# A change to a kernel

A Trainium2 kernel in raw Bass. Each change is traced through the code before it is run; then its result is given, and at the end why.

## The inputs

From the reference program:

~~~python
kernel_name = 'mk_gnn_resnorm_d4_gnn_r32_6cab62'
~~~

The reference program's inputs, by name, type and shape:

~~~text
x: float32 [3125, 16]
src: int32 [103125]
dst: int32 [103125]
edge_attr_16: float32 [103125, 16]
edge_type_8: int32 [103125]
edge_type_90: int32 [103125]
edge_weight: float32 [103125]
L0_gnn_weight: float32 [16]
L0_gnn_self_loop_weight: float32 []
L1_gnn_W_l: float32 [16, 16]
L1_gnn_b_l: float32 [16]
L1_gnn_W_r: float32 [16, 16]
L2_gnn_edge_emb: float32 [8, 256]
L2_gnn_w_ih: float32 [48, 16]
L2_gnn_w_hh: float32 [48, 16]
L2_gnn_b_ih: float32 [48]
L2_gnn_b_hh: float32 [48]
L3_gnn_Ws: float32 [16, 16]
L3_gnn_Wa: float32 [1, 48]
L3_gnn_weight: float32 [30, 16, 16]
L3_gnn_w_comp: float32 [90, 30]
~~~

## The kernel

This version passes the check below. Parts that the changes do not touch are left out, as marked.

~~~python
import concourse.bass as bass
from concourse import mybir
from contextlib import ExitStack
NODES, EDGES, D = 3125, 103125, 16
P = 128
HI = -(-NODES // P)
GROUPS = 5
BLOCKS = HI // GROUPS
SPAN = BLOCKS * P
PADDED = HI * P
TILES = -(-EDGES // P)
WHOLE = EDGES // P
LAST = EDGES - WHOLE * P
T = 13
BATCHES = TILES // T
TURNS = BATCHES // 2
TYPES, RELS, BASES = 8, 90, 30
PARTS = 3
ROW3 = D + 1
CUT = 30
STAGES = 8
ROW_GROUPS, GROUP_ROWS = 4, 32
QUADS = -(-HI // ROW_GROUPS)
EPS = 1e-5
ROUND = float(3 << 22)
GD = GROUPS * D
DUOS = (T + 1) // 2
W = 8
SLOTS = T * W
PAIR = HI * W
BAND = P + W
STEP2 = -(-NODES * 2 * P * T // EDGES)
STEP1 = STEP2 // 2
MARGIN = (P - STEP1) // 2
SPREAD = MARGIN + PADDED + 1
PICKING = (0, 2, 3)
BY_DMA = {0: (4, 5), 2: (4, 5), 3: (6, 6)}
PICKS = {n: [T - k for k in by_slot] for n, by_slot in BY_DMA.items()}
PICKED = max(max(n) for n in PICKS.values())
TYPED = max(PICKS[3])
PICK_BANKS = {0: 3, 2: 2, 3: 2}
PICK_BUFFERS = {0: 2, 2: 2, 3: 1}
PICK_STEP = {0: 128, 2: 86, 3: 86}
SLOT_BANK = {0: 6, 1: 6, 2: 4, 3: 6}
TURN_BANK, WINDOW_BANK = 6, 7
TURN_AT = {2: 128, 3: 256}
COL_GROUPS, GROUP_COLS = 4, 32
HALF = 5
OUT_COLS = [PARTS * D, PARTS * D + 1, D, 2 * D]
FAR_COLS = [PARTS * D, PARTS * D + 1, PARTS * D, PARTS * 2 * D]
FAR_STRIDE = [256, 256, 256, 512]
FAR_BANKS = [3, 3, 3, 5]
GANGS = [(0, 5), (5, 9), (9, 13)]
class Steps:
    def __init__(self, sem):
        self.sem, self.base, self.at, self.turn = sem, 0, 0, None
    def mark(self, ins):
        ins.then_inc(self.sem, 1)
        self.at += 1
    def value(self):
        return self.base + self.at + (0 if self.turn is None else self.turn)
class Room:
    def __init__(self, region, size):
        self.region, self.size, self.at = region, size, 0
    def cut(self, n, dt=None, wide=1):
        lo, self.at = self.at, self.at + n * wide
        assert self.at <= self.size, (self.at, self.size)
        piece = self.region[:, lo:self.at]
        return piece if dt is None else piece.bitcast(dt)
def gnn_kernel(nc, a, tables, out):
    fp32, bf16, fp16, i32 = mybir.dt.float32, mybir.dt.bfloat16, mybir.dt.float16, mybir.dt.int32
    ALU, ACT, AX = mybir.AluOpType, mybir.ActivationFunctionType, mybir.AxisListType
    assert BATCHES * T == TILES and TURNS * 2 == BATCHES and BLOCKS * GROUPS == HI
    with ExitStack() as ctx:
        def sb(name, shape, dt=fp32):
            return ctx.enter_context(nc.sbuf_tensor(name, shape, dt))
        def sem(name):
            return ctx.enter_context(nc.semaphore(name))
        def sems(name, layers=range(4)):
            return {layer: sem(f"{name}{layer}") for layer in layers}
        rows0, rows3 = sb("row_number", [P, TILES]), sb("row3_number", [P, TILES])
# ... lines 82 to 107 left out
        band_room.at = 0
# ... lines 109 to 113 left out
        slots_wide_room.at = 0
        type_all = slots_wide_room.cut(2 * TYPED * P, fp16).rearrange("p (q e) -> p q e", q=2)
        type_lookup = slots_wide_room.cut(2 * TYPED * P).rearrange("p (q e) -> p q e", q=2)
        scored8 = sb("scored8", [P, 2, T, 2 * W])
        slots_scored = sb("slots_scored", [D, T * 2 * W])
        ROOM = max(2 * (GROUPS + 1) * PICKED * P, 4 * DUOS * (P + PAIR) + 2 * (HI * SLOTS + P - SLOTS))
        region = sb("room", [P, ROOM], bf16)
        room = Room(region, ROOM)
        lookup = room.cut(2 * GROUPS * PICKED * P).rearrange("p (q j e) -> p q j e", q=2, j=GROUPS)
        code_all = room.cut(2 * PICKED * P, fp16).rearrange("p (q e) -> p q e", q=2)
        kept_lookup = region[:, ROOM - 2 * GROUPS * TYPED * P:ROOM].rearrange("p (q j e) -> p q j e", q=2, j=GROUPS)
        room = Room(region, ROOM)
        edge_onehot = room.cut(4 * DUOS * (P + PAIR)).rearrange("p (q u c t) -> p q u c t", q=2, u=DUOS, t=2)
        tall = room.cut(2 * (HI * SLOTS + P - SLOTS)).rearrange("p (q c) -> p q c", q=2)
        room = Room(region, ROOM)
        edge_i = {n: room.cut(2 * TILES, i32) for n in ("dst", "src", "type8", "type90", "first", "start")}
        starts = edge_i["start"]
# ... lines 131 to 202 left out
        psum = ctx.enter_context(nc.psum_tensor("psum", [P, 8, 512], fp32))
# ... lines 204 to 219 left out
        codesT_part = sem("codesT_part")
        codes_saved = [sem(f"codes_saved{k}") for k in range(2)]
        filled = sem("filled")
# ... lines 223 to 236 left out
        rows_saved = {1: sem("rows1_saved"), 2: sem("rows2_saved")}
        table3_saved = [sem(f"table3_saved{s}") for s in range(STAGES)]
        stored = sem("stored")
        sums_ready = sem("sums_ready")
        sums_taken = sem("sums_taken")
        spread_ready = sem("spread_ready")
        code_all_ready = {layer: [sem(f"code_all_ready{layer}_{q}") for q in range(2)] for layer in PICKING}
        lookup_saved = [sem(f"lookup_saved_{q}") for q in range(2)]
        lookup_loaded = [sem(f"lookup_loaded_{q}") for q in range(2)]
        gathered = {layer: [sem(f"gathered{layer}_{q}") for q in range(2)] for layer in PICKING}
        pool_turn, pe_turn = sem("pool_turn"), sem("pe_turn")
        ring_ready = sems("ring_ready", PICKING)
        lookup_ready = sems("lookup_ready", PICKING)
        picked = sems("picked", PICKING)
        picked_taken = sems("picked_taken", PICKING)
        reduced = sems("reduced", PICKING)
        rows_taken = sems("rows_taken", PICKING)
        part1_ready = sems("part1_ready", (0, 2))
        rest_ready = sems("rest_ready", (0,))
        part2_ready = sems("part2_ready", (0, 2))
        moving_ready = sems("moving_ready", PICKING)
        onehot_ready = sems("onehot_ready", (0, 3))
# ... lines 259 to 286 left out
        def by_group(t):
            return t.rearrange("p (a j) d -> p j a d", j=BLOCKS)
        def far_sums(layer):
            return flat[:, 0:BLOCKS * FAR_STRIDE[layer]].rearrange("p (j c) -> p j c", j=BLOCKS)
        def far_part(layer, lo):
            c = FAR_COLS[layer]
            return far_sums(layer)[:, :, 0:GROUPS * c].rearrange("p j (a c) -> p j a c", a=GROUPS)[:, :, :, lo:lo + D]
        XPOSE = -(-HI // 4)
        GATES = -(-HI // 8)
# ... lines 296 to 300 left out
        def bank(name):
            return psum[:, 5 + fill_no[name] % 3, :]
        def picked_rows(layer, q):
            at, n, step = 512 * PICK_BANKS[layer] * (q % PICK_BUFFERS[layer]), PICKS[layer][q], PICK_STEP[layer]
            return flat[:, at:at + n * step].rearrange("p (t c) -> p t c", t=n)[:, :, 0:GD]
        matrices = flat[:, 1024:1024 + TYPED * D * D]
        def gang_sums(slot, n):
            return flat[:, 1536 * slot:1536 * slot + 256 * n].rearrange("p (t c) -> p t c", t=n)[:, :, 0:PAIR]
        def turned(c):
            return flat[:, 0:5 * 512].rearrange("p (b c) -> p b c", b=5)[:, :, 0:5 * c].rearrange("p b (h c) -> p b h c", h=5)
        def band_of(q, t):
            return band[:, q, t * P:(t + 1) * P]
        def four(g):
            return range(4 * g, min(4 * g + 4, HI))
        def staged(h, c):
            g, k = h // ROW_GROUPS, h % ROW_GROUPS
            in_group = (len(four(g)) + 1 - k % 2) // 2
            return 6 * g + c * in_group + k // 2 + 1
        def quad(n):
            return psum[:, 4 * (n % 2):4 * (n % 2) + 4, 0:CUT * ROW3]
        block = ctx.enter_context(nc.Block())
        @block.sync
        def _(sp):
            def load_edges(tile, name, s, width=1):
                sp.dma_start(tile[:, 0:WHOLE * width], a[name]).then_inc(s, 16)
                sp.dma_start(tile[0:LAST, WHOLE * width:TILES * width], a[name + "_tail"]).then_inc(s, 16)
            sp.wait_ge(cleared, 1)
            load_edges(edge_i["dst"], "dst", loaded["dst"])
            sp.dma_start(edge_i["first"], a["first"].partition_broadcast(P)).then_inc(loaded["first"], 16)
            load_edges(edge_i["src"], "src", loaded["src"])
            for t in range(T):
                sp.dma_start(slot_first[t * W:(t + 1) * W, :], a["first_by_tile"][t, :].partition_broadcast(W)).then_inc(loaded["first"], 16)
            load_edges(edge_i["type8"], "edge_type_8", loaded["types"])
            load_edges(edge_i["type90"], "edge_type_90", loaded["types"])
# ... lines 335 to 352 left out
            def save_codes(k):
                sp.wait_ge(codesT_part, 2 * (k + 1))
                codes = tables["codes"][k * TILES * P:(k + 1) * TILES * P].rearrange("(t p) -> t p", p=P)
                sp.dma_start(codes[0:whole * P, :].rearrange("(c t) p -> t c p", t=P), codesT[:, k, 0:whole, :]).then_inc(codes_saved[k], 16)
                sp.dma_start(codes[whole * P:TILES, :], codesT[0:TILES - whole * P, k, whole, :]).then_inc(codes_saved[k], 16)
            save_codes(0)
            sp.wait_ge(codes_saved[0], 32)
            sp.wait_ge(far_ready, 1)
            is_far = sp.alloc_register("is_far_sp")
            sp.reg_load(is_far, far[0:1, 0:1])
            def send(layer, b, q):
                n = PICKS[layer][q] * P
                at = b * (T * P) + BY_DMA[layer][q] * P
                sp.dma_start(code_all[:, q, 0:n], tables["codes"][bass.ds(at, n)].partition_broadcast(P)).then_inc(code_all_ready[layer][q], 16)
            def send_types(b, q):
                n = TYPED * P
                at = b * (T * P) + (BY_DMA[3][q] + TILES) * P
                sp.dma_start(type_all[:, q, 0:n], tables["codes"][bass.ds(at, n)].partition_broadcast(P)).then_inc(code_all_ready[3][q], 16)
            def kept(b):
                return tables["lookups"][bass.ds(b * P, P), :].rearrange("p (j e) -> p j e", j=GROUPS)
            def keep_lookup(b, q):
                n = PICKS[2][q] * P
                sp.wait_ge(lookup_ready[2], b + 1)
                sp.dma_start(kept(b), lookup[:, q, :, n - TYPED * P:n]).then_inc(lookup_saved[q], 16)
            def load_lookup(b, q):
                sp.dma_start(kept_lookup[:, q], kept(b)).then_inc(lookup_loaded[q], 16)
            def send_first(layer):
                send(layer, 0, 0)
                send(layer, 1, 1)
            def send_rest(layer):
                with sp.Fori(0, TURNS - 1) as i:
                    for q in range(2):
                        if layer == 2:
                            keep_lookup(i * 2 + q, q)
                        else:
                            sp.wait_ge(lookup_ready[layer], i * 2 + (q + 1))
                        send(layer, i * 2 + 2 + q, q)
                if layer == 2:
                    for q in range(2):
                        keep_lookup(BATCHES - 2 + q, q)
            def load_first():
                for q in range(2):
                    sp.wait_ge(lookup_saved[q], 16 * TURNS)
                for q in range(2):
                    load_lookup(q, q)
                    send_types(q, q)
            def load_rest():
                with sp.Fori(0, TURNS - 1) as i:
                    for q in range(2):
                        sp.wait_ge(picked[3], i * 2 + (q + 1))
                        load_lookup(i * 2 + 2 + q, q)
                        sp.wait_ge(lookup_ready[3], i * 2 + (q + 1))
                        send_types(i * 2 + 2 + q, q)
            sp.wait_ge(edges_ready, 1)
            with sp.If_eq(is_far, 0):
                send_first(0)
            load_edges(attr[:].rearrange("p t d -> p (t d)"), "edge_attr_16", loaded["attr"], D)
            save_codes(1)
            with sp.If_eq(is_far, 0):
                send_rest(0)
            sp.wait_ge(wrel_out, 1)
            sp.dma_start(tables["wrel"].rearrange("(i r o) -> r i o", i=D, r=RELS),
                         wrel_rows[:].rearrange("r (i o) -> r i o", i=D)).then_inc(wrel_saved, 16)
            sp.wait_ge(wrel_saved, 16)
            sp.dma_start(wrel_by_rel[:], tables["wrel"].rearrange("(r c) -> r c", r=RELS)).then_inc(by_rel_loaded, 16)
            sp.wait_ge(cat_ready, 1)
            sp.dma_start(tables["rows1"].rearrange("(h p) d -> p h d", p=P), x).then_inc(rows_saved[1], 16)
            sp.wait_ge(cat_ready, 2)
            for k in range(ROW_GROUPS):
                sp.dma_start(wrel[GROUP_ROWS * k:GROUP_ROWS * k + D, :, 0:D],
                             tables["wrel"].rearrange("(r i o) -> i r o", r=RELS, i=D)).then_inc(wrel_loaded, 16)
            sp.wait_ge(cat_ready, 3)
            sp.dma_start(tables["rows2"].rearrange("(h p) d -> p h d", p=P), x).then_inc(rows_saved[2], 16)
            with sp.If_eq(is_far, 0):
                send_first(2)
                send_rest(2)
            sp.wait_ge(codes_saved[1], 32)
            sp.wait_ge(cat_ready, 5)
            with sp.If_eq(is_far, 0):
                load_first()
            rows3_table = tables["rows3"].rearrange("(h p r) d -> h p (r d)", p=P, r=RELS)
            for h in range(HI):
                sp.wait_ge(staged_act if h % 2 == 0 else staged_dve, staged(h, 2))
                sp.dma_start(rows3_table[h], table3[:, h % STAGES, :]).then_inc(table3_saved[h % STAGES], 16)
            with sp.If_eq(is_far, 0):
# ... lines 438 to 443 left out
        def _(pool):
# ... lines 445 to 454 left out
            def link(ins):
                steps.mark(ins)
                pool.wait_ge(steps.sem, steps.value())
            G = nc.gpsimd
# ... lines 459 to 461 left out
            def table_of(layer):
                return (a["x"], tables["rows1"], tables["rows2"], tables["rows3"])[layer]
            def gather(layer):
                width = ROW3 if layer == 3 else D
                with pool.Fori(0, TURNS) as i:
                    for q in range(2):
# ... lines 468 to 472 left out
                        for t in range(BY_DMA[layer][q]):
                            nc.gpsimd.indirect_dma_start(
                                rows[:, q, t, 0:width], None, table_of(layer),
                                bass.IndirectOffsetOnAxis(row_ring[:, q, t:t + 1], 0)).then_inc(gathered[layer][q], 16)
            def far_gather(layer):
                width = ROW3 if layer == 3 else D
                with pool.Fori(0, TILES) as i:
                    pool.wait_ge(far_index_ready, i + (layer * TILES + 1))
                    pool.sem_inc(pool_turn, 1)
                    nc.gpsimd.indirect_dma_start(
                        far_row[:, 0:width], None, table_of(layer),
                        bass.IndirectOffsetOnAxis(far_index[:, 0:1], 0)).then_inc(far_gathered[layer], 16)
            def score_attributes():
                pool.wait_ge(scores_w_ready, 1)
                pool.wait_ge(loaded["attr"], 32)
                for k in range(0, TILES, TILES // 13):
                    some = attr[:, k:k + TILES // 13, :]
                    link(G.tensor_tensor(some, some, score_wide[:, 1, :].unsqueeze(1).to_broadcast([P, TILES // 13, D]), ALU.mult))
                    n = D // 2
                    while n > 1:
                        link(G.tensor_tensor(some[:, :, 0:n], some[:, :, 0:n], some[:, :, n:2 * n], ALU.add))
                        n //= 2
                    G.tensor_tensor(attr_score[:, k:k + TILES // 13], some[:, :, 0], some[:, :, 1], ALU.add).then_inc(attr_scored, 1)
# ... lines 496 to 512 left out
        def _(act):
            def evacuate(name, dst, src, done, value):
                act.wait_ge(filled, fill_no[name] + 1)
                nc.scalar.copy(dst, src).then_inc(done, 1)
                act.wait_ge(done, value)
                act.sem_inc(emptied[fill_no[name] % 3], 1)
            def transpose_out(step, n, base):
                for g in range(XPOSE):
                    c = 128 * len(four(g))
                    evacuate(f"{step}_xpose{g}", catT[0:n, 512 * g:512 * g + c],
                             bank(f"{step}_xpose{g}")[0:n, 0:c], catT_ready, base + g + 1)
            def picking(layer):
# ... lines 525 to 531 left out
                def fill(b, q):
                    nc.scalar.copy(row_ring[:, q, 0:by_dma[q]], numbers[:, bass.ds(b * T, by_dma[q])]).then_inc(ring_ready[layer], 1)
                def take_slots(b, q):
                    act.wait_ge(scattered[layer], b + 3)
                    act.wait_ge(window_ready[layer], b + 1)
                    if layer == 0:
                        nc.scalar.copy(slots[:, q, 0:PARTS * D], psum[0:SLOTS, SLOT_BANK[0], 0:PARTS * D]).then_inc(slots_out[layer], 1)
                    if layer == 2:
                        at = 512 * SLOT_BANK[2]
                        nc.scalar.copy(slots_typed[0:PARTS * D, :].rearrange("c (y t w) -> c t y w", y=TYPES, w=W),
                                       flat[0:PARTS * D, at:at + T * TYPES * W].rearrange("c (t y w) -> c t y w", t=T, w=W)).then_inc(slots_out[layer], 1)
                    if layer == 3:
                        nc.scalar.copy(slots_scored[:].rearrange("d (k t w) -> d t k w", k=2, w=W),
                                       psum[0:D, SLOT_BANK[3], 0:T * 2 * W].rearrange("d (t k w) -> d t k w", t=T, w=W)).then_inc(slots_out[layer], 1)
                def take_mixed(b):
                    act.wait_ge(slots_mixed_ready, b + 1)
                    nc.scalar.copy(slots_mixed[:], psum[:, TURN_BANK, 0:SLOTS]).then_inc(mixed_out, 1)
                def take_turned(b, q):
                    if layer == 2:
                        take_mixed(b)
                    act.wait_ge(slots_turned[layer], b + 1)
                    act.wait_ge(window_ready[layer], b + 1)
                    nc.scalar.copy(slots[:, q, 0:OUT_COLS[layer]],
                                   psum[0:SLOTS, TURN_BANK, TURN_AT[layer]:TURN_AT[layer] + OUT_COLS[layer]]).then_inc(turned_out[layer], 1)
                def body(b, q, turn, following, before):
                    par = parts[:, q, :].rearrange("p (t k d) -> p t k d", t=T, k=PARTS)
                    act.wait_ge(gathered[layer][q], turn * (16 * by_dma[q]) + 16 * by_dma[q])
                    act.wait_ge(scattered[layer], b + 1)
                    if layer == 3:
                        nc.scalar.copy(msg[:, q, 0:by_dma[q], :], rows[:, q, 0:by_dma[q], 0:D]).then_inc(rows_copied, 1)
                        nc.scalar.copy(scored8[:, q, :, 0:W], onehot8[:, bass.ds(b * T, T), :]).then_inc(onehot_ready[layer], 1)
                    if following:
                        fill(b + 2, q)
                    if layer == 0:
                        act.wait_ge(rows_taken[layer], b + 3)
                        nc.scalar.copy(par[:, :, 0, :], msg[:, q, :, :]).then_inc(part1_ready[layer], 1)
                        nc.scalar.copy(band[:, q, :].rearrange("p (t c) -> p t c", c=BAND)[:, :, 0:W],
                                       onehot8[:, bass.ds(b * T, T), :]).then_inc(onehot_ready[layer], 1)
                        act.wait_ge(rest_ready[layer], b + 1)
                        nc.scalar.copy(par[:, :, 1, :], rest[:]).then_inc(part2_ready[layer], 1)
# ... lines 572 to 594 left out
            def counting():
                act.sem_inc(slots_out[1], 1)
                act.sem_inc(gang_out, 2)
                def take_gang(b, q, k):
                    lo, hi = GANGS[k]
                    act.wait_ge(gang_filled, b * 3 + (k + 7))
                    act.wait_ge(scattered[1], b + 1)
                    nc.scalar.copy(tall[:, q, 0:HI * SLOTS].rearrange("p (h t w) -> p t h w", h=HI, w=W)[:, lo:hi],
                                   gang_sums((q + k) % 2, hi - lo).rearrange("p t (h w) -> p t h w", w=W)).then_inc(gang_out, 1)
                def take_slots(b, q):
                    act.wait_ge(scattered[1], b + 3)
                    act.wait_ge(window_ready[1], b + 1)
                    nc.scalar.copy(slots[:, q, 0:OUT_COLS[1]], psum[0:SLOTS, SLOT_BANK[1], 0:OUT_COLS[1]]).then_inc(slots_out[1], 1)
                def body(b, q, before):
                    take_gang(b, q, 0)
                    if before:
                        take_slots(b - 1, 1 - q)
                    take_gang(b, q, 1)
                    take_gang(b, q, 2)
                body(0, 0, False)
                body(1, 1, True)
                with act.Fori(0, TURNS - 1) as i:
                    for q in range(2):
                        body(i * 2 + (2 + q), q, True)
                take_slots(BATCHES - 1, 1)
            def feed(layer):
                with act.If_eq(is_far, 0):
                    if layer in PICKING:
                        picking(layer)
                    else:
                        counting()
            def root(k):
                act.wait_ge(var_ready, k)
                nc.scalar.activation(var[:], var[:], ACT.Sqrt, bias=eps[:], scale=1.0 / D).then_inc(std_ready, 1)
            evacuate("wrel", wrel_rows[:], bank("wrel")[0:RELS, 0:D * D], wrel_out, 1)
            def codes_out(k):
                last, n = TILES % P, -(-TILES // P) - 5
                evacuate(f"codes{k}_0", codesT[:, k, 0:4, :].rearrange("t c p -> t (c p)"), bank(f"codes{k}_0"), codesT_part, 2 * k + 1)
                b = bank(f"codes{k}_1")
                act.wait_ge(filled, fill_no[f"codes{k}_1"] + 1)
                nc.scalar.copy(codesT[:, k, 4:4 + n, :].rearrange("t c p -> t (c p)"), b[:, 0:n * P])
                nc.scalar.copy(codesT[0:last, k, 4 + n, :], b[0:last, n * P:(n + 1) * P]).then_inc(codesT_part, 1)
                act.wait_ge(codesT_part, 2 * k + 2)
                act.sem_inc(emptied[fill_no[f"codes{k}_1"] % 3], 1)
# ... lines 639 to 673 left out
        def _(dve):
            step = Steps(dve_step)
            def link(ins):
                step.mark(ins)
                dve.wait_ge(step.sem, step.value())
            V = nc.vector
# ... lines 680 to 715 left out
            def whole_of(quotient, size):
                link(V.tensor_scalar(quotient, rows0[:], 1.0 / size, -(size - 1) / (2.0 * size), ALU.mult, ALU.add))
                link(V.tensor_scalar(quotient, quotient, ROUND, -ROUND, ALU.add, ALU.add))
# ... lines 719 to 730 left out
            def empty(name, ins_of):
                dve.wait_ge(filled, fill_no[name] + 1)
                link(ins_of(bank(name)))
                dve.sem_inc(emptied[fill_no[name] % 3], 1)
# ... lines 735 to 739 left out
            def by_batch(t):
                return t.rearrange("p (b t) -> p b t", t=T)
# ... lines 742 to 765 left out
            def near_link(ins):
                near.mark(ins)
                dve.wait_ge(near.sem, near.value())
            def tiles_of(b, lo=0, hi=T):
                return bass.ds(b * T + lo, hi - lo)
            def make_window(layer, b, q):
                dve.wait_ge(window_ready[layer], b + 1)
                V.tensor_scalar(win[:, q, :], count[0:SLOTS, 0:P], slot_code[:, bass.ds(b, 1)], None,
                                ALU.is_equal).then_inc(win_ready[layer], 1)
            def add_window(layer, b, q, turn):
                dve.wait_ge(window_ready[layer], b + 3)
                at, c = bass.ds(turn * STEP2 + q * STEP1, P), OUT_COLS[layer]
                V.tensor_tensor(spread[0:c, at], spread[0:c, at], psum[0:c, WINDOW_BANK, 0:P],
                                ALU.add).then_inc(window_taken[layer], 1)
            def collect(layer):
                c = OUT_COLS[layer]
                dve.wait_ge(window_taken[layer], BATCHES + 1)
                dve.sem_inc(spread_ready, 1)
                dve.wait_ge(sums_ready, layer + 1)
                def by_bank(t):
                    return t.rearrange("p (b h) d -> p b h d", b=5)
                back = turned(c)
                near_link(V.tensor_copy(by_bank(agg[:]), back[:, :, :, 0:D]))
                if layer < 2:
                    for k in range(1, PARTS):
                        near_link(V.tensor_tensor(by_bank(agg[:]), by_bank(agg[:]), back[:, :, :, k * D:(k + 1) * D], ALU.add))
                if layer == 1:
                    near_link(V.tensor_copy(inv_count[:].rearrange("p (b h) -> p b h", b=5), back[:, :, :, c - 1]))
                if layer == 3:
                    near_link(V.tensor_copy(by_bank(agg2[:]), back[:, :, :, D:2 * D]))
                dve.sem_inc(sums_taken, 1)
            def picking(layer):
                by_dma = BY_DMA[layer]
                lookups = (BLOCKS,) if layer == 3 else range(BLOCKS)
                part = [xparts[:, :, k, :].rearrange("p j (d a) -> p j a d", a=GROUPS) for k in range(PARTS)]
                near_link(V.tensor_copy(part[0], by_group(x)))
                near_link(V.tensor_tensor(by_group(square[:]), by_group(x), part[0], ALU.subtract))
                near_link(V.tensor_copy(part[1], by_group(square[:])))
                near_link(V.tensor_tensor(part[2], by_group(square[:]), part[1], ALU.subtract))
                dve.sem_inc(picked_taken[layer], PICK_BUFFERS[layer])
                dve.sem_inc(rows_taken[layer], 2)
                dve.sem_inc(window_taken[layer], 1)
                if layer == 3:
                    dve.sem_inc(matrices_taken, 1)
                def look_up(q, turn, k):
                    if k == lookups[0]:
                        dve.wait_ge(code_all_ready[layer][q], turn * 16 + 16)
                    if k == 0 and layer == 2 and not isinstance(turn, int):
                        dve.wait_ge(lookup_saved[q], turn * 16)
                    n = PICKS[layer][q]
                    if k < BLOCKS:
                        last = V.tensor_scalar(lookup[:, q, k, 0:n * P], code_all[:, q, 0:n * P],
                                               block_code[:, k:k + 1], None, ALU.is_equal)
                    else:
                        last = V.tensor_scalar(type_lookup[0:RELS, q, 0:n * P], type_all[0:RELS, q, 0:n * P],
                                               block_code[0:RELS, 0:1], None, ALU.is_equal)
                    if k == lookups[-1]:
                        last.then_inc(lookup_ready[layer], 1)
                def body(b, q, turn, following, before):
                    n, first = PICKS[layer][q], by_dma[q]
                    par = parts[:, q, :].rearrange("p (t k d) -> p t k d", t=T, k=PARTS)
                    some = iter(lookups)
                    def between():
                        k = next(some, None)
                        if following and k is not None:
                            look_up(q, turn + 1, k)
                    dve.wait_ge(picked[layer], b + 1)
                    mask = masked[:, 0:n * GD]
                    V.tensor_tensor(mask.rearrange("p (t d a) -> p t d a", t=n, a=GROUPS),
# ... lines 835 to 919 left out
                make_window(layer, BATCHES - 2, 0)
                add_window(layer, BATCHES - 3, 1, TURNS - 2)
                make_window(layer, BATCHES - 1, 1)
                for q in range(2):
                    dve.wait_ge(window_taken[layer], BATCHES - 1 + q)
                    add_window(layer, BATCHES - 2 + q, q, TURNS - 1)
                collect(layer)
                if layer == 2:
                    for q in range(2):
                        dve.wait_ge(lookup_saved[q], 16 * TURNS)
            def counting():
                part = [xparts1[:, :, k * D:(k + 1) * D] for k in range(PARTS)]
                V.memset(xparts1[:, :, PARTS * D:PARTS * D + 1], 1.0)
                V.memset(tall[:, :, HI * SLOTS:HI * SLOTS + P - SLOTS], 0.0)
                near_link(V.tensor_copy(part[0], x))
                near_link(V.tensor_tensor(square[:], x, part[0], ALU.subtract))
                near_link(V.tensor_copy(part[1], square[:]))
                V.tensor_tensor(part[2], square[:], part[1], ALU.subtract)
                near_link(V.memset(spread[:], 0.0))
                dve.sem_inc(window_taken[1], 1)
                dve.wait_ge(iota_done, 3)
                def body(b, q, turn, before):
                    dve.wait_ge(gang_filled, b * 3 + 3)
                    for k, (lo, hi) in enumerate(((0, P), (P, P + PAIR))):
                        shape = [P, DUOS, hi - lo, 2]
                        code = codes1[:, bass.ds(b, 1), k, :].rearrange("p b (u t) -> p (b u) t", t=2)
                        last = V.tensor_tensor(edge_onehot[:, q, :, lo:hi, :],
                                               count_twice[:, 0:hi - lo, :].unsqueeze(1).to_broadcast(shape),
                                               code.unsqueeze(2).to_broadcast(shape), ALU.is_equal)
                    last.then_inc(gang_ready, 1)
                    if before >= 1:
                        make_window(1, b - 1, 1 - q)
                    if before >= 2:
                        add_window(1, b - 2, q, turn - 1)
                for b in range(2):
                    body(b, b, 0, b)
                with dve.Fori(0, TURNS - 1) as i:
                    for q in range(2):
                        body(i * 2 + (2 + q), q, i + 1, 2)
                make_window(1, BATCHES - 1, 1)
                for q in range(2):
                    dve.wait_ge(window_taken[1], BATCHES - 1 + q)
                    add_window(1, BATCHES - 2 + q, q, TURNS - 1)
                collect(1)
# ... lines 964 to 967 left out
                def link(ins):
                    away.mark(ins)
                    dve.wait_ge(away.sem, away.value())
# ... lines 971 to 1029 left out
            def scatter(layer):
                with dve.If_eq(is_far, 0):
                    if layer in PICKING:
                        picking(layer)
                    else:
                        counting()
                with dve.Else():
                    far_layer(layer)
            def wide(t, n=D):
                return t.unsqueeze(1).to_broadcast([P, HI, n])
            def each(t):
                return t.unsqueeze(2).to_broadcast([P, HI, D])
# ... lines 1042 to 1118 left out
        def _(pe):
            def start(name):
                n = fill_no[name]
                if n >= 3:
                    pe.wait_ge(emptied[n % 3], n // 3)
                return bank(name)
            def transpose(step, n):
                for g in range(XPOSE):
                    b = start(f"{step}_xpose{g}")
                    for k, h in enumerate(four(g)):
                        last = nc.tensor.transpose(b[0:n, k * P:(k + 1) * P], cat[:, h, 0:n], ident[:])
                    last.then_inc(filled, 1)
# ... lines 1131 to 1148 left out
            def add_slots(layer, b, q):
                c = OUT_COLS[layer]
                if layer >= 2:
                    pe.wait_ge(turned_out[layer], b + 2)
                else:
                    pe.wait_ge(slots_out[layer], b + 2)
                pe.wait_ge(win_ready[layer], b + 1)
                pe.wait_ge(window_taken[layer], b + 1)
                nc.tensor.matmul(psum[0:c, WINDOW_BANK, 0:P], slots[:, q, 0:c], win[:, q, :],
                                 start=True, stop=True).then_inc(window_ready[layer], 1)
            def collect(layer):
                c = OUT_COLS[layer]
                pe.wait_ge(spread_ready, layer + 1)
                for h in range(HI):
                    piece = spread[0:c, MARGIN + h * P:MARGIN + (h + 1) * P]
                    last = nc.tensor.transpose(turned(c)[:, h // 5, h % 5, :], piece, ident[0:c, 0:c])
                last.then_inc(sums_ready, 1)
            def picking(layer):
                pe.sem_inc(scattered[layer], 2)
                pe.sem_inc(window_ready[layer], 2)
                def pick(b, q, turn, lo=0, hi=T):
                    one_hots = kept_lookup if layer == 3 else lookup
                    if lo == 0:
                        if layer == 3:
                            pe.wait_ge(lookup_loaded[q], turn * 16 + 16)
                        else:
                            pe.wait_ge(lookup_ready[layer], b + 1)
                        pe.wait_ge(picked_taken[layer], b + 1)
                    for t in range(lo, min(hi, PICKS[layer][q])):
                        for j in range(BLOCKS):
                            for k in range(PARTS):
                                last = nc.tensor.matmul(picked_rows(layer, q)[:, t, :], one_hots[:, q, j, t * P:(t + 1) * P], xparts[:, j, k, :],
                                                        start=j == 0 and k == 0, stop=j == BLOCKS - 1 and k == PARTS - 1)
                    if hi >= PICKS[layer][q]:
                        last.then_inc(picked[layer], 1)
                def pick_matrices(b, q):
                    pe.wait_ge(lookup_ready[layer], b + 1)
                    pe.wait_ge(matrices_taken, b + 1)
                    for t in range(PICKS[layer][q]):
                        for k in range(PARTS):
                            last = nc.tensor.matmul(matrices[:, t * D * D:(t + 1) * D * D], type_lookup[0:RELS, q, t * P:(t + 1) * P],
                                                    type_parts[:, k, :], start=k == 0, stop=k == PARTS - 1)
                    last.then_inc(matrices_ready, 1)
# ... lines 1192 to 1209 left out
                def mix_types(b):
                    pe.wait_ge(slots_out[2], b + 2)
                    pe.wait_ge(turned_out[2], b + 1)
                    pe.sem_inc(pe_turn, 1)
                    typed = slots_typed[0:PARTS * D, :].rearrange("c (y s) -> c y s", y=TYPES)
                    for k in range(TYPES):
                        at = GROUP_COLS * (k % COL_GROUPS)
                        last = nc.tensor.matmul(psum[at:at + GROUP_COLS, TURN_BANK, 0:SLOTS], emb[:, k, :], typed[:, k],
                                                start=k < COL_GROUPS, stop=k >= TYPES - COL_GROUPS)
                    last.then_inc(slots_mixed_ready, 1)
                def turn_slots(b, q):
# ... lines 1221 to 1232 left out
                    last.then_inc(slots_turned[layer], 1)
                def body(b, q, turn, following, before):
                    if layer == 3 and following >= 1:
                        pick_matrices(b + 1, 1 - q)
# ... lines 1237 to 1274 left out
            def counting():
                pe.sem_inc(scattered[1], 2)
                pe.sem_inc(window_ready[1], 2)
                pe.sem_inc(gang_filled, 6)
                def count_gang(b, q, k):
                    lo, hi = GANGS[k]
                    if k == 0:
                        pe.wait_ge(gang_ready, b + 1)
                    pe.wait_ge(gang_out, b * 3 + (k + 1))
                    for t in range(lo, hi):
                        last = nc.tensor.matmul(gang_sums((q + k) % 2, hi - lo)[:, t - lo, :], edge_onehot[:, q, t // 2, 0:P, t % 2],
                                                edge_onehot[:, q, t // 2, P:P + PAIR, t % 2], start=True, stop=True)
                    last.then_inc(gang_filled, 1)
                def sum_slots(b, q):
                    pe.wait_ge(gang_out, b * 3 + 5)
                    pe.wait_ge(slots_out[1], b + 1)
                    for h in range(HI):
                        last = nc.tensor.matmul(psum[:, SLOT_BANK[1], 0:OUT_COLS[1]], tall[:, q, h * SLOTS:h * SLOTS + P], xparts1[:, h, :],
                                                start=h == 0, stop=h == HI - 1)
                    last.then_inc(scattered[1], 1)
                def body(b, q, before):
                    count_gang(b, q, 0)
                    if before:
                        sum_slots(b - 1, 1 - q)
                    count_gang(b, q, 1)
                    count_gang(b, q, 2)
                    if before:
                        add_slots(1, b - 1, 1 - q)
                body(0, 0, False)
                body(1, 1, True)
                with pe.Fori(0, TURNS - 1) as i:
                    for q in range(2):
                        body(i * 2 + (2 + q), q, True)
                sum_slots(BATCHES - 1, 1)
                add_slots(1, BATCHES - 1, 1)
                collect(1)
            def scatter(layer):
                if layer:
                    pe.wait_ge(sums_taken, layer)
                with pe.If_eq(is_far, 0):
                    if layer in PICKING:
                        picking(layer)
                    else:
                        counting()
                with pe.Else():
                    far_layer(layer)
# ... lines 1321 to 1325 left out
            nc.tensor.matmul(start("bounds")[0:1, 0:1], bounds[:, 0:1], ones[:], start=True, stop=True).then_inc(filled, 1)
            def codes(k, numbers):
                for g in range(2):
                    b = start(f"codes{k}_{g}")
                    for m, t in enumerate(range(4 * g * P, min(4 * (g + 1) * P, TILES), P)):
                        n = min(P, TILES - t)
                        last = nc.tensor.transpose(b[0:n, m * P:(m + 1) * P], numbers[:, t:t + n], ident[:])
                    last.then_inc(filled, 1)
# ... lines 1334 to 1375 left out
            for g in range(QUADS):
                for c in range(3):
                    n = 3 * g + c
                    if n >= 2:
                        for h in four((n - 2) // 3)[-2:]:
                            pe.wait_ge(staged_dve if h % 2 else staged_act, staged(h, (n - 2) % 3))
                    for k, h in enumerate(four(g)):
                        rows_of = slice(GROUP_ROWS * k, GROUP_ROWS * k + D)
# ... lines 1384 to 1389 left out
def kernel(**inputs):
# ... lines 1391 to 1396 left out
    def give(name, x):
        x = _np.ascontiguousarray(x)
        arrays[f"in_{name}"] = x
        given[name] = nc.dram_tensor(f"in_{name}", x.shape, _mybir.dt.from_np(x.dtype), kind="ExternalInput").ap()
# ... lines 1401 to 1418 left out
    give("w_compT", _np.transpose(inputs["L3_gnn_w_comp"]))
    give("bases", _np.transpose(_np.reshape(inputs["L3_gnn_weight"], (D, BASES, D)), (1, 0, 2)))
    f32 = _mybir.dt.float32
    tables = {
        "wrel": nc.dram_tensor("wrel_flat", (RELS * D * D,), f32).ap(),
        "codes": nc.dram_tensor("edge_codes", (2 * TILES * P,), _mybir.dt.float16).ap(),
        "lookups": nc.dram_tensor("pick_one_hots", (BATCHES * P, GROUPS * TYPED * P), _mybir.dt.bfloat16).ap(),
        "rows1": nc.dram_tensor("rows1", (PADDED, D), f32).ap(),
        "rows2": nc.dram_tensor("rows2", (PADDED, D), f32).ap(),
        "rows3": nc.dram_tensor("rows3", (PADDED * RELS, ROW3), f32).ap(),
    }
    out = nc.dram_tensor("out_0", (NODES, D), f32, kind="ExternalOutput").ap()
    gnn_kernel(nc, given, tables, out)
    r = _run(nc, [arrays], core_ids=[0])
    return r.results[0]["out_0"]
~~~

## The check

Each version is built for the chip and then run in the instruction-level simulator with its race detector on. The run must end, and the outputs must be finite and agree with the reference within bounds. A version can fail by a data race, a semaphore race, a deadlock, NaN or inf, wrong values, a read of memory that it has not written, or a refusal by the build. The simulator fills memory that was never written with NaN and refuses most reads of bytes that still belong to an earlier tile. The race detector takes semaphore waits and drains, with what follows from them, as order. Queue order serves between TensorE's matmuls and transposes, except in the row-tile case below; on another engine it does not order a compute instruction's write after an earlier compute instruction's read, whatever the distance. It also counts as data races, when nothing orders them, two engines on one PSUM bank and 32-partition quadrant, reads included; two matmuls from different row tiles of one tiling mode into one bank and quadrant; and two Pool instructions in which different Q7 cores both read or both write the same 16 partitions, the cores being counted from each operand's start partition. A wait on an engine's compute instruction covers its earlier compute instructions. Most reads of SBUF or PSUM bytes last written under another tensor's name are refused, padding included.

## Change 1, to the kernel above

~~~diff
--- before.py
+++ after.py
@@ -34,10 +34,11 @@
 MARGIN = (P - STEP1) // 2
 SPREAD = MARGIN + PADDED + 1
 PICKING = (0, 2, 3)
-BY_DMA = {0: (4, 5), 2: (4, 5), 3: (6, 6)}
+BY_DMA = {0: (4, 4), 2: (5, 5), 3: (6, 6)}
 PICKS = {n: [T - k for k in by_slot] for n, by_slot in BY_DMA.items()}
 PICKED = max(max(n) for n in PICKS.values())
 TYPED = max(PICKS[3])
+KEPT = max(PICKS[2])
 PICK_BANKS = {0: 3, 2: 2, 3: 2}
 PICK_BUFFERS = {0: 2, 2: 2, 3: 1}
 PICK_STEP = {0: 128, 2: 86, 3: 86}
@@ -45,7 +46,7 @@
 TURN_BANK, WINDOW_BANK = 6, 7
 TURN_AT = {2: 128, 3: 256}
 COL_GROUPS, GROUP_COLS = 4, 32
-HALF = 5
+HALF = 4
 OUT_COLS = [PARTS * D, PARTS * D + 1, D, 2 * D]
 FAR_COLS = [PARTS * D, PARTS * D + 1, PARTS * D, PARTS * 2 * D]
 FAR_STRIDE = [256, 256, 256, 512]
@@ -121,7 +122,7 @@
         room = Room(region, ROOM)
         lookup = room.cut(2 * GROUPS * PICKED * P).rearrange("p (q j e) -> p q j e", q=2, j=GROUPS)
         code_all = room.cut(2 * PICKED * P, fp16).rearrange("p (q e) -> p q e", q=2)
-        kept_lookup = region[:, ROOM - 2 * GROUPS * TYPED * P:ROOM].rearrange("p (q j e) -> p q j e", q=2, j=GROUPS)
+        late_lookup = region[:, ROOM - 2 * GROUPS * TYPED * P:ROOM].rearrange("p (q j e) -> p q j e", q=2, j=GROUPS)
         room = Room(region, ROOM)
         edge_onehot = room.cut(4 * DUOS * (P + PAIR)).rearrange("p (q u c t) -> p q u c t", q=2, u=DUOS, t=2)
         tall = room.cut(2 * (HI * SLOTS + P - SLOTS)).rearrange("p (q c) -> p q c", q=2)
@@ -240,13 +241,15 @@
         sums_ready = sem("sums_ready")
         sums_taken = sem("sums_taken")
         spread_ready = sem("spread_ready")
-        code_all_ready = {layer: [sem(f"code_all_ready{layer}_{q}") for q in range(2)] for layer in PICKING}
+        code_all_ready = {layer: [sem(f"code_all_ready{layer}_{q}") for q in range(2)] for layer in (0, 3)}
         lookup_saved = [sem(f"lookup_saved_{q}") for q in range(2)]
-        lookup_loaded = [sem(f"lookup_loaded_{q}") for q in range(2)]
+        late_lookup_loaded = [sem(f"late_lookup_loaded_{q}") for q in range(2)]
+        half_loaded = [[sem(f"half_loaded{h}_{q}") for q in range(2)] for h in range(2)]
+        half_picked = sem("half_picked")
         gathered = {layer: [sem(f"gathered{layer}_{q}") for q in range(2)] for layer in PICKING}
         pool_turn, pe_turn = sem("pool_turn"), sem("pe_turn")
         ring_ready = sems("ring_ready", PICKING)
-        lookup_ready = sems("lookup_ready", PICKING)
+        lookup_ready = sems("lookup_ready", (0, 3))
         picked = sems("picked", PICKING)
         picked_taken = sems("picked_taken", PICKING)
         reduced = sems("reduced", PICKING)
@@ -360,56 +363,63 @@
             sp.wait_ge(far_ready, 1)
             is_far = sp.alloc_register("is_far_sp")
             sp.reg_load(is_far, far[0:1, 0:1])
-            def send(layer, b, q):
-                n = PICKS[layer][q] * P
-                at = b * (T * P) + BY_DMA[layer][q] * P
-                sp.dma_start(code_all[:, q, 0:n], tables["codes"][bass.ds(at, n)].partition_broadcast(P)).then_inc(code_all_ready[layer][q], 16)
+            def send(b, q):
+                n = PICKS[0][q] * P
+                at = b * (T * P) + BY_DMA[0][q] * P
+                sp.dma_start(code_all[:, q, 0:n], tables["codes"][bass.ds(at, n)].partition_broadcast(P)).then_inc(code_all_ready[0][q], 16)
             def send_types(b, q):
                 n = TYPED * P
                 at = b * (T * P) + (BY_DMA[3][q] + TILES) * P
                 sp.dma_start(type_all[:, q, 0:n], tables["codes"][bass.ds(at, n)].partition_broadcast(P)).then_inc(code_all_ready[3][q], 16)
-            def kept(b):
-                return tables["lookups"][bass.ds(b * P, P), :].rearrange("p (j e) -> p j e", j=GROUPS)
+            def kept(b, lo, hi):
+                return tables["lookups"][bass.ds(b * P, P), :].rearrange("p (j e) -> p j e", j=GROUPS)[:, :, lo * P:hi * P]
             def keep_lookup(b, q):
-                n = PICKS[2][q] * P
-                sp.wait_ge(lookup_ready[2], b + 1)
-                sp.dma_start(kept(b), lookup[:, q, :, n - TYPED * P:n]).then_inc(lookup_saved[q], 16)
-            def load_lookup(b, q):
-                sp.dma_start(kept_lookup[:, q], kept(b)).then_inc(lookup_loaded[q], 16)
-            def send_first(layer):
-                send(layer, 0, 0)
-                send(layer, 1, 1)
-            def send_rest(layer):
+                n = PICKS[0][q]
+                sp.wait_ge(lookup_ready[0], b + 1)
+                sp.dma_start(kept(b, 0, KEPT), lookup[:, q, :, (n - KEPT) * P:n * P]).then_inc(lookup_saved[q], 16)
+            def load_half(b, q, h):
+                lo, hi = ((0, HALF), (HALF, KEPT))[h]
+                sp.dma_start(lookup[:, q, :, lo * P:hi * P], kept(b, lo, hi)).then_inc(half_loaded[h][q], 16)
+            def load_late(b, q):
+                sp.dma_start(late_lookup[:, q], kept(b, KEPT - TYPED, KEPT)).then_inc(late_lookup_loaded[q], 16)
+            def send_rest():
                 with sp.Fori(0, TURNS - 1) as i:
                     for q in range(2):
-                        if layer == 2:
-                            keep_lookup(i * 2 + q, q)
-                        else:
-                            sp.wait_ge(lookup_ready[layer], i * 2 + (q + 1))
-                        send(layer, i * 2 + 2 + q, q)
-                if layer == 2:
-                    for q in range(2):
-                        keep_lookup(BATCHES - 2 + q, q)
-            def load_first():
+                        keep_lookup(i * 2 + q, q)
+                        send(i * 2 + 2 + q, q)
+                for q in range(2):
+                    keep_lookup(BATCHES - 2 + q, q)
+            def load_halves():
                 for q in range(2):
                     sp.wait_ge(lookup_saved[q], 16 * TURNS)
                 for q in range(2):
-                    load_lookup(q, q)
+                    for h in range(2):
+                        load_half(q, q, h)
+                with sp.Fori(0, TURNS - 1) as i:
+                    for q in range(2):
+                        sp.wait_ge(half_picked, i * 2 + (q + 1))
+                        load_half(i * 2 + 2 + q, q, 0)
+                        sp.wait_ge(picked[2], i * 2 + (q + 1))
+                        load_half(i * 2 + 2 + q, q, 1)
+            def load_first():
+                for q in range(2):
+                    load_late(q, q)
                     send_types(q, q)
             def load_rest():
                 with sp.Fori(0, TURNS - 1) as i:
                     for q in range(2):
                         sp.wait_ge(picked[3], i * 2 + (q + 1))
-                        load_lookup(i * 2 + 2 + q, q)
+                        load_late(i * 2 + 2 + q, q)
                         sp.wait_ge(lookup_ready[3], i * 2 + (q + 1))
                         send_types(i * 2 + 2 + q, q)
             sp.wait_ge(edges_ready, 1)
             with sp.If_eq(is_far, 0):
-                send_first(0)
+                send(0, 0)
+                send(1, 1)
             load_edges(attr[:].rearrange("p t d -> p (t d)"), "edge_attr_16", loaded["attr"], D)
             save_codes(1)
             with sp.If_eq(is_far, 0):
-                send_rest(0)
+                send_rest()
             sp.wait_ge(wrel_out, 1)
             sp.dma_start(tables["wrel"].rearrange("(i r o) -> r i o", i=D, r=RELS),
                          wrel_rows[:].rearrange("r (i o) -> r i o", i=D)).then_inc(wrel_saved, 16)
@@ -424,8 +434,7 @@
             sp.wait_ge(cat_ready, 3)
             sp.dma_start(tables["rows2"].rearrange("(h p) d -> p h d", p=P), x).then_inc(rows_saved[2], 16)
             with sp.If_eq(is_far, 0):
-                send_first(2)
-                send_rest(2)
+                load_halves()
             sp.wait_ge(codes_saved[1], 32)
             sp.wait_ge(cat_ready, 5)
             with sp.If_eq(is_far, 0):
@@ -796,7 +805,7 @@
                 dve.sem_inc(sums_taken, 1)
             def picking(layer):
                 by_dma = BY_DMA[layer]
-                lookups = (BLOCKS,) if layer == 3 else range(BLOCKS)
+                lookups = {0: range(BLOCKS), 2: (), 3: (BLOCKS,)}[layer]
                 part = [xparts[:, :, k, :].rearrange("p j (d a) -> p j a d", a=GROUPS) for k in range(PARTS)]
                 near_link(V.tensor_copy(part[0], by_group(x)))
                 near_link(V.tensor_tensor(by_group(square[:]), by_group(x), part[0], ALU.subtract))
@@ -810,7 +819,7 @@
                 def look_up(q, turn, k):
                     if k == lookups[0]:
                         dve.wait_ge(code_all_ready[layer][q], turn * 16 + 16)
-                    if k == 0 and layer == 2 and not isinstance(turn, int):
+                    if k == 0 and not (isinstance(turn, int) and turn == 0):
                         dve.wait_ge(lookup_saved[q], turn * 16)
                     n = PICKS[layer][q]
                     if k < BLOCKS:
@@ -924,7 +933,7 @@
                     dve.wait_ge(window_taken[layer], BATCHES - 1 + q)
                     add_window(layer, BATCHES - 2 + q, q, TURNS - 1)
                 collect(layer)
-                if layer == 2:
+                if layer == 0:
                     for q in range(2):
                         dve.wait_ge(lookup_saved[q], 16 * TURNS)
             def counting():
@@ -1167,19 +1176,24 @@
                 pe.sem_inc(scattered[layer], 2)
                 pe.sem_inc(window_ready[layer], 2)
                 def pick(b, q, turn, lo=0, hi=T):
-                    one_hots = kept_lookup if layer == 3 else lookup
+                    one_hots = late_lookup if layer == 3 else lookup
+                    n = PICKS[layer][q]
                     if lo == 0:
+                        if layer == 0:
+                            pe.wait_ge(lookup_ready[layer], b + 1)
                         if layer == 3:
-                            pe.wait_ge(lookup_loaded[q], turn * 16 + 16)
-                        else:
-                            pe.wait_ge(lookup_ready[layer], b + 1)
+                            pe.wait_ge(late_lookup_loaded[q], turn * 16 + 16)
                         pe.wait_ge(picked_taken[layer], b + 1)
-                    for t in range(lo, min(hi, PICKS[layer][q])):
+                    for t in range(lo, min(hi, n)):
+                        if layer == 2 and t in (0, HALF):
+                            pe.wait_ge(half_loaded[t // HALF][q], turn * 16 + 16)
                         for j in range(BLOCKS):
                             for k in range(PARTS):
                                 last = nc.tensor.matmul(picked_rows(layer, q)[:, t, :], one_hots[:, q, j, t * P:(t + 1) * P], xparts[:, j, k, :],
                                                         start=j == 0 and k == 0, stop=j == BLOCKS - 1 and k == PARTS - 1)
-                    if hi >= PICKS[layer][q]:
+                        if layer == 2 and t == HALF - 1:
+                            last.then_inc(half_picked, 1)
+                    if hi >= n:
                         last.then_inc(picked[layer], 1)
                 def pick_matrices(b, q):
                     pe.wait_ge(lookup_ready[layer], b + 1)
@@ -1422,7 +1436,7 @@
     tables = {
         "wrel": nc.dram_tensor("wrel_flat", (RELS * D * D,), f32).ap(),
         "codes": nc.dram_tensor("edge_codes", (2 * TILES * P,), _mybir.dt.float16).ap(),
-        "lookups": nc.dram_tensor("pick_one_hots", (BATCHES * P, GROUPS * TYPED * P), _mybir.dt.bfloat16).ap(),
+        "lookups": nc.dram_tensor("pick_one_hots", (BATCHES * P, GROUPS * KEPT * P), _mybir.dt.bfloat16).ap(),
         "rows1": nc.dram_tensor("rows1", (PADDED, D), f32).ap(),
         "rows2": nc.dram_tensor("rows2", (PADDED, D), f32).ap(),
         "rows3": nc.dram_tensor("rows3", (PADDED * RELS, ROW3), f32).ap(),
~~~

### Trace

**Step 1. Diff inventory.**
- `BY_DMA` becomes 0:(4,4), 2:(5,5), 3:(6,6), so `PICKS` is 0:[9,9], 2:[8,8], 3:[7,7]. `PICKED`=9, `TYPED`=7, new `KEPT`=8.
- `HALF` goes 5 to 4.
- `kept_lookup` is renamed `late_lookup` with the same slice.
- Semaphores: `code_all_ready` and `lookup_ready` lose layer 2. `late_lookup_loaded`, `half_loaded[h][q]` and `half_picked` are added.
- SP: layer 0 one-hots are saved to DRAM, `load_halves` brings them back for layer 2, and `load_late` serves layer 3.
- DVE: layer 2 has no lookups. The `lookup_saved` waits move to layer 0.
- PE: `pick` gets half waits and the `half_picked` increment.
- The DRAM table `lookups` widens to `GROUPS * KEPT * P`.

**Step 2. Constants and space.** HI=25, BLOCKS=5, TILES=806, BATCHES=62, TURNS=31. `ROOM` = max(2·6·9·128=13824, 28·328+2·2624=14432) = 14432, unchanged. `lookup` covers elements 0..11519, `code_all` 11520..13823 and `late_lookup` 5472..14431. Semaphores grow by two net (11 to 13 among the edited names). The Trainium skill's overview gives 256 per core; the full count is not printed.

**Step 3. Which tiles are kept?** In layer 0, n=9 for both q, and local tile 0 is batch tile 4. `lookup[:, q, :, (n - KEPT) * P:n * P]` is local 1..8, thus batch tiles 5..12. Layer 2 gathers 5 by DMA and picks 5..12: `lookup[..., 0:4P]` gets kept 0..3 and `4P:8P` gets kept 4..7. Layer 3 reads `kept(b, KEPT - TYPED, KEPT)` = kept 1..7 = batch tiles 6..12, and `BY_DMA[3]`=6. All shapes agree: [128,5,1024], [128,5,512], [128,5,896]. Row b·128 with 5120 elements fits the table. The values match.

**Step 4. Layer 0 save loop.** For b=0: SP waits `lookup_ready[0]`≥1, saves, then sends codes for batch 2. DVE `look_up(q, 1, k)` at k=0 waits `lookup_saved[q]`≥16, since the new test skips only integer turn 0. A middle trip with turn 15 waits 240, the fifteen earlier saves on that q. The last saves are b=60 and 61, after the loop; the total per q is 31·16=496. Can two saves share a semaphore in flight? The save for b+2 needs `lookup_ready[0]`≥b+3, whose DVE write waited for the earlier save, so no. `code_all[:, q]` is overwritten only after `lookup_ready`≥b+1, inside `keep_lookup`. Does waiting on SP create a cycle at turn 1? The same look-up already needed `send(2,0)` issued after `save_codes(1)`, so no new upstream wait appears.

**Step 5. Layer 1 reuses the room.** `tall` and `edge_onehot` overlay `lookup`. DVE leaves layer 0 only after `dve.wait_ge(lookup_saved[q], 16 * TURNS)` for both q, and the ACT writes of `tall` follow PE work gated by `gang_ready`. No save still reads the region.

**Step 6. Layer 2 loads.** SP first passes `cat_ready`≥3, the point at which it stores the layer 1 result as rows2. That result depends on `sums_ready`, after all PE reads of `tall` and `edge_onehot`; the PE in turn waited for `gang_out` and `gang_ready`. The increment itself is in left-out norm code. SP then waits `lookup_saved`≥496 for each q, which orders the DRAM reads after the DRAM writes. The DMA skill page makes the full completion count the proof of landing, and both waits are for full counts.

**Step 7. Half protocol by numbers.** Batches 0 and 1 load both halves; each `half_loaded[h][q]`=16. PE pick(0,0) at t=0 waits `half_loaded[0][0]`≥16 and at t=4 waits `half_loaded[1][0]`≥16. After t=3, `half_picked`=1, and SP overwrites columns 0:512 for batch 2. After t=7, `picked[2]`=1, and SP overwrites columns 512:1024. For i=15, q=1 the waits are 32 and 32, batch 31, loading batch 33. The last is i=29, q=1: waits 60, loads batch 61, so each semaphore ends at 496. A later load is issued only after PE has passed the full count of its predecessor, so no two loads share a count. PE goes first half, second half, next batch, and SP follows the same order, so no cycle shows.

**Step 8. Split calls.** Call ranges in the left-out body presumably use (0,HALF) and (HALF,T). With n=8, hi=4 increments only `half_picked`; with hi=13 only `picked`. Even a full-range call puts the two increments on different matmuls. The `turn` argument is shared with layer 3's load wait; the body calls are left out.

**Step 9. DVE layer 2.** `lookups` is `()`, so `between` gets None and calls nothing. `lookups[0]` is evaluated only inside `look_up`. The prologue is left out; a loop over `lookups` would emit nothing.

**Step 10. Layer 3.** `load_first` lost its `lookup_saved` wait, but `load_halves` already holds it earlier on SP under the same `is_far` condition. `late_lookup` overlaps `lookup` at 5472..11519; `sp.wait_ge(cat_ready, 5)` stands before it, as layer 2 picks must be done. The last half loads were consumed by PE before that.

**Step 11. PSUM, layer 0.** For q=1 the span is 1536..2687: banks 3, 4 and now 5 with t=8. It held 8 tiles before, banks 3 and 4. `SLOT_BANK[0]`=6 and the window bank is 7, so nothing printed in the loop uses bank 5. Could an earlier fill in bank 5 (`5 + fill_no[name] % 3`) still be read by ACT, for example a `codes1` evacuation? `pick` waits for DVE's `lookup_ready` and `picked_taken`, neither of which names ACT. The PSUM page makes a TensorE write against a ScalarE read in one bank and quadrant a collision. `fill_no`, the ACT call order and the place of pick(1,1) are left out, so this stays open as a possible fault. At the end of layer 0, `spread_ready` from DVE orders its bank 5 reads before later fills.

**Step 12. Layer 2 banks.** Each q uses 8·86=688 columns: q=0 in banks 0 and 1, q=1 in banks 2 and 3. Tile 5 ends at 510 and tile 6 starts at 516, so no matmul crosses a bank.

**Step 13. Weighing.** The riskiest printed new access is the DMA overwrite of `lookup` halves while PE picks; `sp.wait_ge(half_picked, i * 2 + (q + 1))` and the `picked[2]` wait close it. The layer 0 save is closed by DVE's `lookup_saved` wait. The residual risk is bank 5 at the first q=1 pick against an unfinished ACT evacuation, a data race if it exists. The printed lines favour a pass.

Verdict before the run: it passes the check (chance of passing: 68 in 100).

### Result

The version failed with a data race.

~~~text
PsumBankConflict: PSUM bank conflict (core 0): PE WRITE(psum) and the earlier Activation READ(psum) both use PSUM bank 5, partitions 0-31, and nothing orders them: the earlier instruction is Activation instruction #5 and engine PE is only synchronized with Activation instructions through #4.
Prior Instruction I-730 : ACT TensorCopy wait:S[filled]>=7 out=[dt.float16@catT_set+896:[[6400, 128], [1, 512]]] in=[dt.float32@psum_set+2560:[[4096, 128], [1, 512]]]  update:S[codesT_part]++1
Current Instruction I-3339 :  PE Matmult out=[dt.float32@psum_set+2560:[[4096, 128], [1, 80]]] in=[dt.bfloat16@xparts_set:[[1200, 128], [1, 80]], dt.bfloat16@room_set+6784:[[14432, 128], [1, 128]]] start_tensor_calc=True stop_tensor_calc=False tile_size=(128, 128) tile_position=(0, 0) 
~~~

## Trying a fix

Step 11 left this open. The prior read at `psum_set+2560` is the `codes1_0` evacuation from bank 5, fill 6 by `filled`>=7; the matmul there is tile 8 of a q=1 pick, 1536 + 8·128. PE knows ACT only through #4, so it needs the `emptied[0]` count that follows #5.

~~~diff
--- before.py
+++ after.py
@@ -1176,4 +1176,7 @@
                 pe.sem_inc(scattered[layer], 2)
                 pe.sem_inc(window_ready[layer], 2)
+                if layer == 0:
+                    n = fill_no["codes1_0"]
+                    pe.wait_ge(emptied[n % 3], n // 3 + 1)
                 def pick(b, q, turn, lo=0, hi=T):
                     one_hots = late_lookup if layer == 3 else lookup
~~~

Fill 6 gives `emptied[0]`>=3. ACT raises that count after waiting for its copy through `codesT_part`, so every layer 0 pick follows the read. Fills 0 and 3 were covered by `start`, and a fill 9 would wait for the same count. The new risk is a deadlock if the left-out order put the `codes1_0` fill or its evacuation behind the picks; the message shows that read first. A fault hidden in the left-out bodies remains possible. Chance of passing: 85 in 100.

The patched version passed the check.

The pass confirms that waiting for the `emptied[0]` count closes the race and that the wait completes; the patched version was not run on a chip. It cures the fault with more order than needed: batch 0's pick and tiles 0 to 7 of batch 1's stay out of bank 5 but wait too, which gives up their overlap with the copy. A wait just before tile 8 of a q=1 pick should keep that overlap; that form was not run.

## Why change 1 failed

Whoever writes a PSUM bank needs an order after another engine's last access, read or write, to the same bank and 32-partition quadrant, whatever the columns; the PSUM page of the Trainium skill makes a simultaneous TensorE write and ScalarE read of one bank and quadrant a hardware error with wrong data, so a chip is exposed whenever the two overlap. Before the change, q=1 had eight tiles, columns 1536..2559, and stayed in banks 3 and 4.

The trace in hindsight. Step 11 found the place and then left it open, and step 13 favoured a pass. The assumption left unchecked was that some other order would cover the copy.

The printed SP order spoke against that. `send(0, 0)` and `send(1, 1)` stand before `save_codes(1)`, whose wait on `codesT_part` is where SP would learn of the copy, and of SP's later work batch 1's look-up needs only the earlier send. PE's own guard on evacuation banks, `pe.wait_ge(emptied[n % 3], n // 3)`, is in `start`, which `pick` never calls.

To carry over. When a change gives a PSUM slot one more tile, recompute its last column, and for each newly reached bank look for the waits that order the writer after every other engine's last read or write there in the same quadrants; if no printed wait does, directly or through another engine, weigh it as the leading fault.
